# A change to a kernel

A Trainium2 kernel in raw Bass. Each change is traced through the code before it is run; then its result is given, and at the end why.

## The inputs

From the reference program:

~~~python
kernel_name = 'mk_dlrm_tower_d1_rec_r8_303dd6'
~~~

The reference program's inputs, by name, type and shape:

~~~text
dense_ctx: float32 [1024, 16]
ids: int32 [1024, 32]
tbl_0: float32 [12500, 64]
tbl_1: float32 [125000, 64]
tbl_2: float32 [1000, 64]
tbl_3: float32 [12500, 64]
tbl_4: float32 [12500, 64]
tbl_5: float32 [125000, 64]
tbl_6: float32 [12500, 64]
tbl_7: float32 [125000, 64]
tbl_8: float32 [1000, 64]
tbl_9: float32 [1000, 64]
tbl_10: float32 [1000, 64]
tbl_11: float32 [1000, 64]
tbl_12: float32 [1250, 64]
tbl_13: float32 [1000, 64]
tbl_14: float32 [1250, 64]
tbl_15: float32 [12500, 64]
tbl_16: float32 [1250, 64]
tbl_17: float32 [1000, 64]
tbl_18: float32 [12500, 64]
tbl_19: float32 [1250, 64]
tbl_20: float32 [12500, 64]
tbl_21: float32 [12500, 64]
tbl_22: float32 [1250, 64]
tbl_23: float32 [1000, 64]
tbl_24: float32 [1250, 64]
tbl_25: float32 [1250, 64]
tbl_26: float32 [1000, 64]
tbl_27: float32 [1000, 64]
tbl_28: float32 [1000, 64]
tbl_29: float32 [1000, 64]
tbl_30: float32 [1000, 64]
tbl_31: float32 [1000, 64]
W_top1: float32 [512, 512]
b_top1: float32 [512]
W_top2: float32 [512, 256]
b_top2: float32 [256]
W_top3: float32 [256, 1]
L0_rec_kernel: float32 [64, 496, 64]
~~~

## The kernel

This version passes the check below. Lines that stand in the diff are not repeated here, as marked.

~~~python
from contextlib import ExitStack
import numpy as np
# ... lines 3 to 9 stand in the diff
AX_X = mybir.AxisListType.X
P = 128
FIELDS = 32
EMBED = 64
BATCH = 1024
DENSE = 16
# ... lines 16 to 126 stand in the diff
        b1_sb = sb("b1_sb", [P, 4])
# ... lines 128 to 156 stand in the diff
        block = ctx.enter_context(nc.Block())
# ... lines 158 to 249 stand in the diff
                if step == 0:
                    last = nc.scalar.activation(h0_t[:], mlp_ps[:], ACT.Copy)
                elif step == 1:
                    for m in range(4):
                        last = nc.scalar.activation(h1_t[:, m], mlp_ps[:, m], ACT.Relu, bias=b1_sb[:, m:m + 1])
                elif step == 2:
# ... lines 256 to 408 stand in the diff
                                                    start=(c == 0), stop=(c == 3))
                elif step == 2:
                    for m in range(2):
                        for c in range(4):
                            last = nc.tensor.matmul(mlp_ps[:, m], w2_sb[:, c, m * P:(m + 1) * P], h1_t[:, c],
                                                    start=(c == 0), stop=(c == 3))
                else:
                    for c in range(2):
# ... lines 417 to 471 stand in the diff
        "w3": by_partition(inputs["W_top3"]),
        "ident": np.eye(P, dtype=np.float32),
        "pick": pick,
    }
    for f in range(FIELDS):
        arrays[f"tbl_{f}"] = np.asarray(inputs[f"tbl_{f}"])
    nc = bacc.Bacc("TRN2", target_bir_lowering=False, num_devices=1)
    ap = {n: nc.dram_tensor(n, a.shape, mybir.dt.from_np(a.dtype), kind="ExternalInput").ap()
          for n, a in arrays.items()}
    out = nc.dram_tensor("out", (1, BATCH), F32, kind="ExternalOutput").ap()
    build(nc, ap["ids"], [ap[f"tbl_{f}"] for f in range(FIELDS)], ap["k_pairs"], ap["dense"],
          ap["w1"], ap["b1"], ap["w2"], ap["b2"], ap["w3"], ap["ident"], ap["pick"], out)
    r = run_bass_kernel_spmd(nc, [arrays], core_ids=[0])
    return r.results[0]["out"].reshape(BATCH, 1)
~~~

## The check

Each version is built for the chip and then run in the instruction-level simulator with its race detector on. The run must end, and the outputs must be finite and agree with the reference within bounds. A version can fail by a data race, a semaphore race, a deadlock, NaN or inf, wrong values, a read of memory that it has not written, or a refusal by the build. The simulator fills memory that was never written with NaN and refuses most reads of bytes that still belong to an earlier tile. The race detector takes semaphore waits and drains, with what follows from them, as order. Queue order serves between TensorE's matmuls and transposes, except in the row-tile case below; on another engine it does not order a compute instruction's write after an earlier compute instruction's read, whatever the distance. It also counts as data races, when nothing orders them, two engines on one PSUM bank and 32-partition quadrant, reads included; two matmuls from different row tiles of one tiling mode into one bank and quadrant; and two Pool instructions in which different Q7 cores both read or both write the same 16 partitions, the cores being counted from each operand's start partition. A wait on an engine's compute instruction covers its earlier compute instructions. Most reads of SBUF or PSUM bytes last written under another tensor's name are refused, padding included.

## Change 1, to the kernel above

~~~diff
--- before.py
+++ after.py
@@ -3,7 +3,6 @@
 import concourse.bass as bass
 from concourse import mybir
 F32 = mybir.dt.float32
-F32R = mybir.dt.float32r
 I32 = mybir.dt.int32
 ALU = mybir.AluOpType
 ACT = mybir.ActivationFunctionType
@@ -16,111 +15,106 @@
 HID1, HID2 = 512, 256
 TILES = BATCH // P
 PAIRS = FIELDS * (FIELDS - 1) // 2
-BANK = 8
-FULL = 2 * BANK
-GROUP = 4
-GROUPS = FIELDS // GROUP
-AHEAD = 3
-DSLOTS = AHEAD + 1
-CHUNK = FULL
-CHUNKS = PAIRS // CHUNK
-USLOTS = 3
-PSLOTS = 4
-KSLOTS = PSLOTS * FULL // CHUNK
-TURNED_FIELDS = [18, 19, 22, 23, 26, 27, 30, 31]
-LOW = FULL // 2
-def pair(j, i):
-    return j * (j - 1) // 2 + i
+HALVES = 2
+SLOTS = 8
+BANK = SLOTS * EMBED
+GROUPS = 4
+GROUP = FIELDS // GROUPS
+GROUP_PAIRS = GROUP // 2
+def full(m, c):
+    return [(m, SLOTS * c, SLOTS, 0)]
+def ragged(a):
+    m, i = GROUP_PAIRS * a, SLOTS * a
+    return [(m + 1, i, 3, 0), (m + 2, i, 5, 3)], [(m, i, 1, 0), (m + 3, i, 7, 1)]
 def plan_blocks():
-    groups = []
-    for g in range(GROUPS):
-        fields = range(max(1, GROUP * g), GROUP * g + GROUP)
-        turned = [[(j, 0, FULL)] for j in fields if j in TURNED_FIELDS]
-        straight = [[(j, 0, FULL)] for j in fields if j >= FULL and j not in TURNED_FIELDS]
-        rest = [(j, FULL if j >= FULL else 0, j % FULL) for j in fields if j % FULL]
-        left = sum(n for _, _, n in rest)
-        bins = -(-left // FULL)
-        while rest:
-            width = max(w for n in range(len(rest) + 1) if (w := sum(n for _, _, n in rest[:n])) <= FULL)
-            if width == 0 or left - width > FULL * (bins - 1):
-                width = -(-left // bins)
-            block, room = [], width
-            while rest and room:
-                j, i, n = rest.pop(0)
-                take = min(n, room)
-                block.append((j, i, take))
-                room -= take
-                left -= take
-                if take < n:
-                    rest.insert(0, (j, i + take, n - take))
-            bins -= 1
-            straight.append(block)
-        blocks = []
+    blocks = []
+    for a in range(GROUPS):
+        x, y = ragged(a)
+        fulls = [full(GROUP_PAIRS * a + d, c) for d in range(GROUP_PAIRS) for c in range(a)]
+        if a < 2:
+            blocks += [(b, False) for b in [x, *fulls, y]]
+            continue
+        straight = [x, y] if a == 2 else [fulls.pop(), x, fulls.pop(), y]
+        if a == 2:
+            straight.insert(1, fulls.pop())
+            straight.insert(2, fulls.pop())
+        step = len(fulls) / len(straight)
         for n, b in enumerate(straight):
-            blocks.append(b)
-            blocks += turned[n * len(turned) // len(straight):(n + 1) * len(turned) // len(straight)]
-        groups.append(blocks)
-    return groups
-GROUP_BLOCKS = plan_blocks()
-BLOCKS = [b for g in GROUP_BLOCKS for b in g]
+            blocks += [(f, True) for f in fulls[round(n * step):round((n + 1) * step)]]
+            blocks.append((b, False))
+    return blocks
+PLAN = plan_blocks()
+BLOCKS = [b for b, _ in PLAN]
+TURNED = [t for _, t in PLAN]
 NB = len(BLOCKS)
-FIRST = [sum(len(b) for b in GROUP_BLOCKS[:g]) for g in range(GROUPS + 1)]
-WIDTH = [sum(n for _, _, n in b) for b in BLOCKS]
-TURNED = [b[0][0] in TURNED_FIELDS and b[0][1] == 0 for b in BLOCKS]
 NT = sum(TURNED)
 NS = NB - NT
-T_INDEX = [sum(TURNED[:k]) for k in range(NB)]
-S_INDEX = [k - T_INDEX[k] for k in range(NB)]
-COLUMN = [sum(w for w, t in zip(WIDTH[:k], TURNED) if not t) for k in range(NB)]
-STRAIGHT = PAIRS - NT * FULL
-SHARES = [0.44] * 4 + [0.5] * 4
-ON_ACT = [min(WIDTH[k] - 1, round(WIDTH[k] * SHARES[BLOCKS[k][-1][0] // GROUP])) for k in range(NB)]
-SUMS = NT * FULL // 2
+T_INDEX = [sum(TURNED[:n]) for n in range(NB)]
+S_INDEX = [n - T_INDEX[n] for n in range(NB)]
+GROUP_OF = [max(m for m, _, _, _ in b) // GROUP_PAIRS for b in BLOCKS]
+FIRST = [GROUP_OF.index(g) for g in range(GROUPS)]
+LOW = SLOTS // 2
+ON_DVE = 5
+USLOTS = 3
+SRING = 6
+TRING = 4
+EMBS = 3
+LAG = 3
+def places(n):
+    out = []
+    for half in range(HALVES):
+        for m, i0, w, at in BLOCKS[n]:
+            out += [(half * SLOTS + at + d, i0 + d, 2 * m + half) for d in range(w) if i0 + d < 2 * m + half]
+    return out
+def act_slots(n):
+    return [s for s, _, _ in places(n) if s < HALVES * SLOTS - ON_DVE]
+COLUMN = [sum(len(places(k)) for k in range(n) if not TURNED[k]) for n in range(NB)]
+STRAIGHT = sum(len(places(n)) for n in range(NB) if not TURNED[n])
+S_CHUNKS = (STRAIGHT + DENSE) // P
+T_CHUNKS = NT * HALVES * SLOTS // P
+CHUNKS = S_CHUNKS + T_CHUNKS
 QUAD = 32
-assert NB % USLOTS == 0 and 2 * NB % PSLOTS == 0
-assert SUMS == P // 2 and STRAIGHT + DENSE == 3 * P
-def product_slot(u, k):
-    return (u * NB + k) % PSLOTS
+SUMS = P // 2
+assert (STRAIGHT + DENSE) % P == 0 and (NT * HALVES * SLOTS) % P == 0 and CHUNKS == 4
+assert FIRST == sorted(FIRST) and all(not t for t in TURNED[:8])
 def sum_place(g):
-    return QUAD * (g % (P // QUAD)), g // (P // QUAD)
+    return g // SUMS, QUAD * (g % (P // QUAD)), g % SUMS // (P // QUAD)
+def pair_row(i, j):
+    return i * (2 * FIELDS - i - 1) // 2 + j - i - 1
 def w1_rows():
-    pairs = [(i, j) for k in range(NB) if not TURNED[k] for j, i0, n in BLOCKS[k] for i in range(i0, i0 + n)]
-    rows = [i * (2 * FIELDS - i - 1) // 2 + j - i - 1 for i, j in pairs]
+    rows = [pair_row(i, j) for n in range(NB) if not TURNED[n] for _, i, j in places(n)]
     rows += range(PAIRS, PAIRS + DENSE)
-    rows += [None] * P
-    for k in range(NB):
-        for i in range(FULL if TURNED[k] else 0):
-            quad, place = sum_place(T_INDEX[k] * LOW + i // 2)
-            j = BLOCKS[k][0][0]
-            rows[3 * P + quad + 2 * place + i % 2] = i * (2 * FIELDS - i - 1) // 2 + j - i - 1
+    rows += [None] * (T_CHUNKS * P)
+    for n in range(NB):
+        if TURNED[n]:
+            (m, i0, _, _), = BLOCKS[n]
+            for half in range(HALVES):
+                for d in range(SLOTS):
+                    chunk, quad, place = sum_place((T_INDEX[n] * HALVES + half) * LOW + d // 2)
+                    rows[(S_CHUNKS + chunk) * P + quad + 2 * place + d % 2] = pair_row(i0 + d, 2 * m + half)
     return rows
-MLP_PE_AT = {5: 0, 8: 1, 11: 2, 14: 3}
-MLP_ACT_AT = {4: 0, 7: 1, 10: 2, 13: 3}
+K_PER_LOAD = 2
 STEPS = 4
-TURN_AT = [0, 4, 8, 12, 17, 22, 27, 33]
-ROUND_AT = {max(k - 1, 0): g for g, k in enumerate(TURN_AT)}
-SPLIT_AT = {k + 1: g for g, k in enumerate(TURN_AT)}
-assert all(TURN_AT[g + 1] >= TURN_AT[g] + 2 for g in range(GROUPS - 1))
-assert all(FIRST[g] <= TURN_AT[g] + 1 < NB for g in range(GROUPS))
-EARLY_AT = {9: 0, 14: 1, 19: 2}
+MLP_PE_AT = {2: 0, 4: 1, 6: 2, 8: 3}
+MLP_ACT_AT = {1: 0, 3: 1, 5: 2, 7: 3}
+TURN_AT = {12: 0, 17: 1, 22: 2, 27: 3}
+COPY_AT = {13: 0, 18: 1, 23: 2, 28: 3}
 def build(nc, ids, tables, k_pairs, dense, w1, b1, w2, b2, w3, ident, pick, out):
     with ExitStack() as ctx:
         def sb(name, shape, dt=F32):
             return ctx.enter_context(nc.sbuf_tensor(name, shape, dt))
         def sem(name):
             return ctx.enter_context(nc.semaphore(name))
-        k_split = sb("k_split", [P, PAIRS * EMBED], F32R)
-        emb = [sb(f"emb{u}", [P, FIELDS * EMBED]) for u in range(2)]
-        split_t = sb("split_t", [P, 2, GROUP // 2, 2, P], F32R)
-        twice_t = sb("twice_t", [P, DSLOTS, GROUP // 2, 2, 2, P], F32R)
-        low_t = [sb(f"low_t{u}", [P, LOW, P]) for u in range(2)]
-        prod = sb("prod", [P, PSLOTS, FULL * EMBED])
-        k_raw = prod[0:EMBED].rearrange("p s (c n) -> p (s c) n", n=CHUNK * EMBED)
-        h0 = [sb(f"h0_{u}", [P, STRAIGHT + DENSE]) for u in range(2)]
+        k_sb = sb("k_sb", [P, NB * BANK])
+        emb = [sb(f"emb{u}", [P, FIELDS * EMBED]) for u in range(EMBS)]
+        emb_t = [sb(f"emb_t{u}", [P, FIELDS // 2, P]) for u in range(2)]
+        prod_s = [sb(f"prod_s{s}", [P, HALVES * BANK]) for s in range(SRING)]
+        prod_t = [sb(f"prod_t{s}", [P, HALVES * BANK]) for s in range(TRING)]
+        h0 = [sb(f"h0_{t}", [P, STRAIGHT + DENSE]) for t in range(TILES)]
         h0_t = sb("h0_t", [P, 4, P])
         h1_t = sb("h1_t", [P, 4, P])
         h2_t = sb("h2_t", [P, 2, P])
-        y_row = sb("y_row", [1, P])
+        y_row = sb("y_row", [1, BATCH])
         w1_sb = sb("w1_sb", [P, 4, HID1])
         w2_sb = sb("w2_sb", [P, 4, HID2])
         w3_sb = sb("w3_sb", [P, 2])
@@ -128,29 +122,23 @@
         b2_sb = sb("b2_sb", [P, 2])
         id_sb = sb("id_sb", [P, P])
         pick_sb = sb("pick_sb", [P, 62])
-        ids_all = sb("ids_all", [P, TILES, FIELDS], I32)
-        ids_now = [sb(f"ids_now{u}", [P, FIELDS], I32) for u in range(2)]
-        u_ps = [ctx.enter_context(nc.psum_tensor(f"u_ps{s}", [P, FULL * EMBED], F32)) for s in range(USLOTS)]
-        t_ps = ctx.enter_context(nc.psum_tensor("t_ps", [P, 512], F32))[:, 0:GROUP // 2 * P].rearrange(
-            "p (m b) -> p m b", b=P)
+        ids_sb = sb("ids_sb", [P, TILES, FIELDS], I32)
+        u_ps = [ctx.enter_context(nc.psum_tensor(f"u_ps{s}", [P, HALVES * BANK], F32)) for s in range(USLOTS)]
+        t_ps = ctx.enter_context(nc.psum_tensor("t_ps", [P, GROUP_PAIRS, P], F32))
         mlp_ps = ctx.enter_context(nc.psum_tensor("mlp_ps", [P, 4, P], F32))
         ids_loaded = sem("ids_loaded")
-        ids_copied = sem("ids_copied")
         id_loaded = sem("id_loaded")
         weights_loaded = sem("weights_loaded")
-        dense_loaded = [sem(f"dense_loaded{u}") for u in range(2)]
-        gathered = [[sem(f"gathered{u}_{g}") for g in range(GROUPS)] for u in range(2)]
-        k_loaded = [sem(f"k_loaded{s}") for s in range(KSLOTS)]
-        k_hi_done = sem("k_hi_done")
-        k_lo_done = sem("k_lo_done")
+        dense_loaded = sem("dense_loaded")
+        gathered = [[sem(f"gathered{b}_{g}") for g in range(GROUPS)] for b in range(EMBS)]
+        k_loaded = [sem(f"k_loaded{c}") for c in range(NB // K_PER_LOAD)]
         transposed = sem("transposed")
-        hi_done = sem("hi_done")
-        lo_done = sem("lo_done")
-        doubled = [sem(f"doubled{s}") for s in range(DSLOTS)]
+        copied = sem("copied")
         u_ready = sem("u_ready")
         multiplied = sem("multiplied")
         summed_v = sem("summed_v")
         summed_a = sem("summed_a")
+        picked = sem("picked")
         mlp_mm = sem("mlp_mm")
         mlp_out = sem("mlp_out")
         stored = sem("stored")
@@ -158,92 +146,49 @@
         @block.gpsimd
         def _(pool):
             pool.wait_ge(ids_loaded, 16)
-            copies_register = pool.alloc_register("copies")
-            def tile(t, u):
-                copies = t + 1
-                if not isinstance(t, int):
-                    pool.reg_mov(copies_register, t + 1)
-                    copies = pool.snap(copies_register)
-                nc.gpsimd.tensor_copy(ids_now[u][:], ids_all[:, t, :]).then_inc(ids_copied, 1)
-                pool.wait_ge(ids_loaded, 16)
-                pool.wait_ge(ids_copied, copies)
+            for t in range(TILES):
+                if t >= EMBS:
+                    pool.wait_ge(multiplied, (t - EMBS + 1) * NB)
                 for f in range(FIELDS):
                     nc.gpsimd.indirect_dma_start(
-                        emb[u][:, f * EMBED:(f + 1) * EMBED], None, tables[f],
-                        bass.IndirectOffsetOnAxis(ap=ids_now[u][:, f:f + 1], axis=0),
-                    ).then_inc(gathered[u][f // GROUP], 16)
-            tile(0, 0)
-            tile(1, 1)
-            with pool.Fori(1, TILES // 2) as it:
-                for u in range(2):
-                    t = 2 * it + u
-                    pool.wait_ge(multiplied, (t - 1) * NB)
-                    tile(t, u)
+                        emb[t % EMBS][:, f * EMBED:(f + 1) * EMBED], None, tables[f],
+                        bass.IndirectOffsetOnAxis(ap=ids_sb[:, t, f:f + 1], axis=0),
+                    ).then_inc(gathered[t % EMBS][f // GROUP], 16)
         @block.sync
         def _(sp):
-            sp.dma_start(ids_all[:], ids.rearrange("(t p) f -> p t f", p=P)).then_inc(ids_loaded, 16)
+            sp.dma_start(ids_sb[:], ids.rearrange("(t p) f -> p t f", p=P)).then_inc(ids_loaded, 16)
             sp.dma_start(id_sb[:], ident).then_inc(id_loaded, 16)
-            sp.dma_start(pick_sb[:], pick).then_inc(id_loaded, 16)
-            def double(t, g):
-                sp.wait_ge(lo_done, t * GROUPS + g + 1)
-                for parity in range(2):
-                    for half in range(2):
-                        sp.dma_start(
-                            twice_t[half * EMBED:(half + 1) * EMBED, g % DSLOTS, :, parity].bitcast(F32),
-                            split_t[parity * EMBED:(parity + 1) * EMBED, g % 2].bitcast(F32),
-                        ).then_inc(doubled[g % DSLOTS], 16)
-            def load_dense(t, u):
-                sp.dma_start(h0[u][:, STRAIGHT:], dense[bass.ts(t, P), :]).then_inc(dense_loaded[u], 16)
-            def tile(t, u, last=False):
-                for g in range(GROUPS):
-                    if g + AHEAD < GROUPS:
-                        double(t, g + AHEAD)
-                    elif not last:
-                        double(t + 1, g + AHEAD - GROUPS)
-                    if g == 1:
-                        load_dense(t, u)
-            for c in range(CHUNKS):
-                if c >= KSLOTS:
-                    sp.wait_ge(k_lo_done, c - KSLOTS + 1)
-                sp.dma_start(
-                    k_raw[:, c % KSLOTS], k_pairs[:, c * CHUNK * EMBED:(c + 1) * CHUNK * EMBED],
-                ).then_inc(k_loaded[c % KSLOTS], 16)
-                if c - KSLOTS in EARLY_AT:
-                    double(0, EARLY_AT[c - KSLOTS])
+            for c in range(NB // K_PER_LOAD):
+                cols = slice(c * K_PER_LOAD * BANK, (c + 1) * K_PER_LOAD * BANK)
+                sp.dma_start(k_sb[:, cols], k_pairs[:, cols]).then_inc(k_loaded[c], 16)
+                if c == 3:
+                    sp.dma_start(pick_sb[:], pick).then_inc(id_loaded, 16)
+            for t in range(TILES):
+                sp.dma_start(h0[t][:, STRAIGHT:], dense[bass.ts(t, P), :]).then_inc(dense_loaded, 16)
             sp.dma_start(w1_sb[:], w1.rearrange("(c p) n -> p c n", p=P)).then_inc(weights_loaded, 16)
             sp.dma_start(w2_sb[:], w2.rearrange("(c p) n -> p c n", p=P)).then_inc(weights_loaded, 16)
             sp.dma_start(w3_sb[:], w3).then_inc(weights_loaded, 16)
             sp.dma_start(b1_sb[:], b1).then_inc(weights_loaded, 16)
             sp.dma_start(b2_sb[:], b2).then_inc(weights_loaded, 16)
-            tile(0, 0)
-            with sp.Fori(1, TILES - 1, 2) as t1:
-                for d in range(2):
-                    tile(t1 + d, (1 + d) % 2)
-            tile(TILES - 1, (TILES - 1) % 2, last=True)
+            for t in range(TILES):
+                sp.wait_ge(mlp_out, STEPS * (t + 1))
+                sp.dma_start(out[:, bass.ts(t, P)], y_row[:, bass.ts(t, P)]).then_inc(stored, 16)
             sp.wait_ge(stored, 16 * TILES)
         @block.scalar
         def _(act):
-            act.sem_inc(mlp_out, 1)
-            def round_k(c):
-                act.wait_ge(k_loaded[c % KSLOTS], 16 * (c // KSLOTS + 1))
-                nc.scalar.activation(
-                    k_split[0:EMBED, c * CHUNK * EMBED:(c + 1) * CHUNK * EMBED], k_raw[:, c % KSLOTS], ACT.Copy,
-                ).then_inc(k_hi_done, 1)
-            def round_group(t, g, u, reused=True):
+            def copy_group(t, g):
                 act.wait_ge(transposed, t * GROUPS + g + 1)
-                if reused:
-                    before = g - 2 if g >= 2 else g - 2 + GROUPS
-                    turn = (t if g >= 2 else t - 1) * (GROUPS // DSLOTS) + before // DSLOTS
-                    act.wait_ge(doubled[before % DSLOTS], 64 * (turn + 1))
-                if g < LOW // (GROUP // 2):
-                    nc.scalar.activation(low_t[u][:, g * GROUP // 2:(g + 1) * GROUP // 2], t_ps, ACT.Copy)
-                nc.scalar.activation(split_t[:, g % 2, :, 0], t_ps, ACT.Copy).then_inc(hi_done, 1)
-            def sum_block(t, u, k):
-                act.wait_ge(multiplied, t * NB + k + 1)
-                for n in range(ON_ACT[k]):
-                    product = prod[:, product_slot(u, k), n * EMBED:(n + 1) * EMBED]
-                    last = nc.scalar.activation(product, product, ACT.Copy,
-                                                accum_out=h0[u][:, COLUMN[k] + n:COLUMN[k] + n + 1])
+                if t >= 2:
+                    act.wait_ge(multiplied, (t - 1) * NB)
+                nc.scalar.activation(emb_t[t % 2][:, g * GROUP_PAIRS:(g + 1) * GROUP_PAIRS], t_ps[:], ACT.Copy,
+                                     ).then_inc(copied, 1)
+            def sum_block(t, n):
+                act.wait_ge(multiplied, t * NB + n + 1)
+                product = prod_s[(t * NS + S_INDEX[n]) % SRING]
+                for at, s in enumerate(act_slots(n)):
+                    slot = product[:, s * EMBED:(s + 1) * EMBED]
+                    column = COLUMN[n] + at
+                    last = nc.scalar.activation(slot, slot, ACT.Copy, accum_out=h0[t][:, column:column + 1])
                 last.then_inc(summed_a, 1)
             def mlp_step(t, step):
                 act.wait_ge(mlp_mm, STEPS * t + step + 1)
@@ -256,153 +201,121 @@
                     for m in range(2):
                         last = nc.scalar.activation(h2_t[:, m], mlp_ps[:, m], ACT.Relu, bias=b2_sb[:, m:m + 1])
                 else:
-                    act.wait_ge(stored, 16 * t)
-                    last = nc.scalar.activation(y_row[:], mlp_ps[0:1, 0], ACT.Copy)
+                    last = nc.scalar.activation(y_row[:, bass.ts(t, P)], mlp_ps[0:1, 0], ACT.Copy)
                 last.then_inc(mlp_out, 1)
-                if step == STEPS - 1:
-                    act.wait_ge(mlp_out, STEPS * t + STEPS + 1)
-                    act.dma_start(out[:, bass.ts(t, P)], y_row[:]).then_inc(stored, 16)
-            def tile(t, u, first=False, last=False):
-                for g in range(GROUPS):
-                    for k in range(FIRST[g], FIRST[g + 1]):
-                        if not first and k in MLP_ACT_AT:
-                            mlp_step(t - 1, MLP_ACT_AT[k])
-                        if k in ROUND_AT:
-                            ahead = ROUND_AT[k] + AHEAD
-                            if ahead < GROUPS:
-                                round_group(t, ahead, u)
-                            elif not last:
-                                round_group(t + 1, ahead - GROUPS, 1 - u)
-                        if not TURNED[k]:
-                            sum_block(t, u, k)
-            for c in range(CHUNKS):
-                round_k(c)
-                if c in EARLY_AT:
-                    round_group(0, EARLY_AT[c], 0, reused=EARLY_AT[c] >= 2)
-            tile(0, 0, first=True)
-            act.wait_ge(weights_loaded, 80)
-            with act.Fori(1, TILES - 1, 2) as t1:
-                for d in range(2):
-                    tile(t1 + d, (1 + d) % 2)
-            tile(TILES - 1, (TILES - 1) % 2, last=True)
+            for t in range(TILES):
+                if t == 1:
+                    act.wait_ge(weights_loaded, 80)
+                for n in range(NB):
+                    if t > 0 and n in MLP_ACT_AT:
+                        mlp_step(t - 1, MLP_ACT_AT[n])
+                    if t == 0 and n in FIRST:
+                        copy_group(0, FIRST.index(n))
+                    if t + 1 < TILES and n in COPY_AT:
+                        copy_group(t + 1, COPY_AT[n])
+                    if not TURNED[n]:
+                        sum_block(t, n)
             for step in range(STEPS):
                 mlp_step(TILES - 1, step)
         @block.vector
         def _(dve):
-            def split_k(c):
-                cols = slice(c * CHUNK * EMBED, (c + 1) * CHUNK * EMBED)
-                dve.wait_ge(k_hi_done, c + 1)
-                nc.vector.tensor_tensor(k_split[EMBED:P, cols], k_raw[:, c % KSLOTS],
-                                        k_split[0:EMBED, cols].bitcast(F32), ALU.subtract).then_inc(k_lo_done, 1)
-            def split_group(t, g):
-                dve.wait_ge(hi_done, t * GROUPS + g + 1)
-                nc.vector.tensor_tensor(split_t[:, g % 2, :, 1], t_ps,
-                                        split_t[:, g % 2, :, 0].bitcast(F32), ALU.subtract).then_inc(lo_done, 1)
-            def multiply(t, u, k):
-                dve.wait_ge(u_ready, t * NB + k + 1)
-                before, turn = (k - PSLOTS, t) if k >= PSLOTS else (k - PSLOTS + NB, t - 1)
-                if not TURNED[before] and not (k < PSLOTS and isinstance(t, int) and t == 0):
-                    dve.wait_ge(summed_a, turn * NS + S_INDEX[before] + 1)
-                    dve.wait_ge(summed_v, turn * NS + S_INDEX[before] + 1)
-                product = prod[:, product_slot(u, k)]
-                if TURNED[k]:
-                    last = nc.vector.tensor_tensor(product, u_ps[k % USLOTS][:],
-                                                   low_t[u][:].rearrange("p m b -> p (m b)"), ALU.mult)
-                at = 0
-                for j, i, n in BLOCKS[k] if not TURNED[k] else ():
-                    cols = slice(at * EMBED, (at + n) * EMBED)
-                    last = nc.vector.tensor_tensor(product[:, cols], u_ps[k % USLOTS][:, cols],
-                                                   emb[u][:, i * EMBED:(i + n) * EMBED], ALU.mult)
-                    at += n
+            def multiply(t, n):
+                dve.wait_ge(u_ready, t * NB + n + 1)
+                u = u_ps[(t * NB + n) % USLOTS][:].rearrange("p (h x) -> p h x", h=HALVES)
+                if TURNED[n]:
+                    at = t * NT + T_INDEX[n]
+                    if at >= TRING:
+                        dve.wait_ge(picked, at - TRING + 1)
+                    (_, i0, _, _), = BLOCKS[n]
+                    low = emb_t[t % 2][:, i0 // 2:i0 // 2 + LOW, :].rearrange("p k b -> p (k b)")
+                    last = nc.vector.tensor_tensor(
+                        prod_t[at % TRING][:].rearrange("p (h x) -> p h x", h=HALVES), u,
+                        low.unsqueeze(1).to_broadcast([P, HALVES, BANK]), ALU.mult)
+                else:
+                    at = t * NS + S_INDEX[n]
+                    if at >= SRING:
+                        dve.wait_ge(summed_a, at - SRING + 1)
+                        dve.wait_ge(summed_v, at - SRING + 1)
+                    product = prod_s[at % SRING][:].rearrange("p (h x) -> p h x", h=HALVES)
+                    for _, i0, w, s in BLOCKS[n]:
+                        cols = slice(s * EMBED, (s + w) * EMBED)
+                        low = emb[t % EMBS][:, i0 * EMBED:(i0 + w) * EMBED]
+                        last = nc.vector.tensor_tensor(
+                            product[:, :, cols], u[:, :, cols],
+                            low.unsqueeze(1).to_broadcast([P, HALVES, w * EMBED]), ALU.mult)
                 last.then_inc(multiplied, 1)
-            def sum_block(t, u, k):
-                dve.wait_ge(multiplied, t * NB + k + 1)
-                product = prod[:, product_slot(u, k), ON_ACT[k] * EMBED:WIDTH[k] * EMBED]
-                nc.vector.tensor_reduce(h0[u][:, COLUMN[k] + ON_ACT[k]:COLUMN[k] + WIDTH[k]],
-                                        product.rearrange("p (n e) -> p n e", e=EMBED), AX_X, ALU.add,
+            def sum_block(t, n):
+                dve.wait_ge(multiplied, t * NB + n + 1)
+                product = prod_s[(t * NS + S_INDEX[n]) % SRING]
+                cols = slice((HALVES * SLOTS - ON_DVE) * EMBED, HALVES * SLOTS * EMBED)
+                column = COLUMN[n] + len(act_slots(n))
+                nc.vector.tensor_reduce(h0[t][:, column:column + ON_DVE],
+                                        product[:, cols].rearrange("p (n e) -> p n e", e=EMBED), AX_X, ALU.add,
                                         ).then_inc(summed_v, 1)
-            def tile(t, u, last=False):
-                for g in range(GROUPS):
-                    for k in range(FIRST[g], FIRST[g + 1]):
-                        if k in SPLIT_AT:
-                            ahead = SPLIT_AT[k] + AHEAD
-                            if ahead < GROUPS:
-                                split_group(t, ahead)
-                            elif not last:
-                                split_group(t + 1, ahead - GROUPS)
-                        multiply(t, u, k)
-                        if k > 0 and not TURNED[k - 1]:
-                            sum_block(t, u, k - 1)
+            for t in range(TILES):
+                for n in range(NB):
+                    multiply(t, n)
+                    if n > 0 and not TURNED[n - 1]:
+                        sum_block(t, n - 1)
                 if not TURNED[NB - 1]:
-                    sum_block(t, u, NB - 1)
-            for c in range(CHUNKS):
-                split_k(c)
-                if c in EARLY_AT:
-                    split_group(0, EARLY_AT[c])
-            dve.wait_ge(k_lo_done, CHUNKS)
-            tile(0, 0)
-            with dve.Fori(1, TILES - 1, 2) as t1:
-                for d in range(2):
-                    tile(t1 + d, (1 + d) % 2)
-            tile(TILES - 1, (TILES - 1) % 2, last=True)
+                    sum_block(t, NB - 1)
         @block.tensor
         def _(pe):
-            def transpose_group(t, g, u):
-                turn = (t // 2 if isinstance(t, int) else (t - u) // 2) + 1
-                pe.wait_ge(gathered[u][g], 16 * GROUP * turn)
-                if g > 0 or not isinstance(t, int) or t > 0:
-                    pe.wait_ge(lo_done, t * GROUPS + g)
-                for m in range(GROUP // 2):
-                    f = GROUP * g + 2 * m
-                    last = nc.tensor.transpose(t_ps[:, m], emb[u][:, f * EMBED:(f + 2) * EMBED], id_sb[:])
+            def transpose_group(t, g):
+                pe.wait_ge(gathered[t % EMBS][g], 16 * GROUP * (t // EMBS + 1))
+                if t > 0 or g > 0:
+                    pe.wait_ge(copied, t * GROUPS + g)
+                for d in range(GROUP_PAIRS):
+                    m = GROUP_PAIRS * g + d
+                    last = nc.tensor.transpose(t_ps[:, d], emb[t % EMBS][:, 2 * m * EMBED:(2 * m + 2) * EMBED], id_sb[:])
                 last.then_inc(transposed, 1)
-            def block_u(t, k):
-                if k >= USLOTS or not isinstance(t, int) or t > 0:
-                    pe.wait_ge(multiplied, t * NB + k + 1 - USLOTS)
-                at = 0
-                for j, i, n in BLOCKS[k]:
-                    slot = j // GROUP % DSLOTS
-                    if TURNED[k]:
-                        for m in range(LOW):
-                            for part in range(2):
+            def block_u(t, n):
+                at = t * NB + n
+                pe.wait_ge(copied, t * GROUPS + GROUP_OF[n] + 1)
+                if at >= USLOTS:
+                    pe.wait_ge(multiplied, at - USLOTS + 1)
+                if t == 0:
+                    pe.wait_ge(k_loaded[n // K_PER_LOAD], 16)
+                u = u_ps[at % USLOTS]
+                for m, _, w, s in BLOCKS[n]:
+                    if TURNED[n]:
+                        for d in range(LOW):
+                            for half in range(HALVES):
+                                rows = slice(half * EMBED, (half + 1) * EMBED)
                                 last = nc.tensor.matmul(
-                                    u_ps[k % USLOTS][:, m * P:(m + 1) * P],
-                                    k_split[:, pair(j, 2 * m) * EMBED:pair(j, 2 * m + 2) * EMBED],
-                                    twice_t[:, slot, j % GROUP // 2, j % 2, part],
-                                    start=(part == 0), stop=(part == 1))
+                                    u[:, half * BANK + d * P:half * BANK + (d + 1) * P],
+                                    k_sb[rows, n * BANK + d * P:n * BANK + (d + 1) * P],
+                                    emb_t[t % 2][rows, m], start=True, stop=True)
                         continue
-                    done = 0
-                    while done < n:
-                        m = min(n - done, BANK - (at + done) % BANK)
-                        dst = u_ps[k % USLOTS][:, (at + done) * EMBED:(at + done + m) * EMBED]
-                        src = k_split[:, (pair(j, i) + done) * EMBED:(pair(j, i) + done + m) * EMBED]
-                        for part in range(2):
-                            last = nc.tensor.matmul(dst, twice_t[:, slot, j % GROUP // 2, j % 2, part], src,
-                                                    start=(part == 0), stop=(part == 1))
-                        done += m
-                    at += n
+                    for half in range(HALVES):
+                        rows = slice(half * EMBED, (half + 1) * EMBED)
+                        last = nc.tensor.matmul(
+                            u[:, half * BANK + s * EMBED:half * BANK + (s + w) * EMBED],
+                            emb_t[t % 2][rows, m],
+                            k_sb[rows, n * BANK + s * EMBED:n * BANK + (s + w) * EMBED], start=True, stop=True)
                 last.then_inc(u_ready, 1)
-            def sum_turned(t, u, k):
-                if T_INDEX[k] == 0:
-                    pe.wait_ge(mlp_out, STEPS * t + 1)
-                pe.wait_ge(multiplied, t * NB + k + 1)
-                for m in range(LOW):
-                    quad, place = sum_place(T_INDEX[k] * LOW + m)
-                    last = nc.tensor.matmul(mlp_ps[quad:quad + QUAD, 3],
+            def pick_sums(t, n):
+                if T_INDEX[n] == 0 and t > 0:
+                    pe.wait_ge(mlp_out, STEPS * t)
+                pe.wait_ge(multiplied, t * NB + n + 1)
+                product = prod_t[(t * NT + T_INDEX[n]) % TRING]
+                for d in range(HALVES * LOW):
+                    chunk, quad, place = sum_place(T_INDEX[n] * HALVES * LOW + d)
+                    last = nc.tensor.matmul(mlp_ps[quad:quad + QUAD, S_CHUNKS + chunk],
                                             pick_sb[:, 30 - 2 * place:62 - 2 * place],
-                                            prod[:, product_slot(u, k), m * P:(m + 1) * P],
+                                            product[:, d * P:(d + 1) * P],
                                             start=(place == 0), stop=(place == QUAD // 2 - 1))
-            def mlp_step(t, u, step):
-                if step > 0:
-                    pe.wait_ge(mlp_out, STEPS * t + step + 1)
+                last.then_inc(picked, 1)
+            def mlp_step(t, step):
                 if step == 0:
                     pe.wait_ge(summed_v, (t + 1) * NS)
                     pe.wait_ge(summed_a, (t + 1) * NS)
-                    turn = (t // 2 if isinstance(t, int) else (t - u) // 2) + 1
-                    pe.wait_ge(dense_loaded[u], 16 * turn)
-                    for c in range(3):
-                        last = nc.tensor.transpose(mlp_ps[:, c], h0[u][:, c * P:(c + 1) * P], id_sb[:])
-                elif step == 1:
+                    for c in range(S_CHUNKS):
+                        last = nc.tensor.transpose(mlp_ps[:, c], h0[t][:, c * P:(c + 1) * P], id_sb[:])
+                    last.then_inc(mlp_mm, 1)
+                    return
+                pe.wait_ge(mlp_out, STEPS * t + step)
+                if step == 1:
                     for m in range(4):
                         for c in range(4):
                             last = nc.tensor.matmul(mlp_ps[:, m], w1_sb[:, c, m * P:(m + 1) * P], h0_t[:, c],
@@ -417,55 +330,48 @@
                         last = nc.tensor.matmul(mlp_ps[0:1, 0], w3_sb[:, c:c + 1], h2_t[:, c],
                                                 start=(c == 0), stop=(c == 1))
                 last.then_inc(mlp_mm, 1)
-            def tile(t, u, first=False, last=False):
-                for g in range(GROUPS):
-                    for k in range(FIRST[g], FIRST[g + 1]):
-                        if not first and k in MLP_PE_AT:
-                            mlp_step(t - 1, 1 - u, MLP_PE_AT[k])
-                        if k == FIRST[g]:
-                            pe.wait_ge(doubled[g % DSLOTS], 64 * (t * (GROUPS // DSLOTS) + g // DSLOTS + 1))
-                        block_u(t, k)
-                        if k >= USLOTS and TURNED[k - USLOTS]:
-                            sum_turned(t, u, k - USLOTS)
-                        elif k < USLOTS and not first and TURNED[k - USLOTS + NB]:
-                            sum_turned(t - 1, 1 - u, k - USLOTS + NB)
-                        if k in TURN_AT:
-                            ahead = TURN_AT.index(k) + AHEAD
-                            if ahead < GROUPS:
-                                transpose_group(t, ahead, u)
-                            elif not last:
-                                transpose_group(t + 1, ahead - GROUPS, 1 - u)
             pe.wait_ge(id_loaded, 32)
-            for g in range(AHEAD):
-                transpose_group(0, g, 0)
-            pe.wait_ge(k_lo_done, CHUNKS)
-            tile(0, 0, first=True)
-            pe.wait_ge(weights_loaded, 80)
-            with pe.Fori(1, TILES - 1, 2) as t1:
-                for d in range(2):
-                    tile(t1 + d, (1 + d) % 2)
-            tile(TILES - 1, (TILES - 1) % 2, last=True)
-            for k in range(NB - USLOTS, NB):
-                if TURNED[k]:
-                    sum_turned(TILES - 1, (TILES - 1) % 2, k)
+            for t in range(TILES):
+                if t == 1:
+                    pe.wait_ge(weights_loaded, 80)
+                    pe.wait_ge(dense_loaded, 16 * TILES)
+                for n in range(NB):
+                    if t > 0 and n in MLP_PE_AT:
+                        mlp_step(t - 1, MLP_PE_AT[n])
+                    if t == 0 and n in FIRST:
+                        transpose_group(0, FIRST.index(n))
+                    block_u(t, n)
+                    if n >= LAG and TURNED[n - LAG]:
+                        pick_sums(t, n - LAG)
+                    elif n < LAG and t > 0 and TURNED[n - LAG + NB]:
+                        pick_sums(t - 1, n - LAG + NB)
+                    if t + 1 < TILES and n in TURN_AT:
+                        transpose_group(t + 1, TURN_AT[n])
+            for n in range(NB - LAG, NB):
+                if TURNED[n]:
+                    pick_sums(TILES - 1, n)
             for step in range(STEPS):
-                mlp_step(TILES - 1, (TILES - 1) % 2, step)
+                mlp_step(TILES - 1, step)
 def by_partition(v):
     return np.ascontiguousarray(np.asarray(v).reshape(-1, P).T)
+def k_by_block(k):
+    order = np.full((HALVES, NB, SLOTS), PAIRS)
+    for n in range(NB):
+        for s, i, j in places(n):
+            order[s // SLOTS, n, s % SLOTS] = pair_row(i, j)
+    padded = np.concatenate([k, np.zeros((EMBED, 1, EMBED), k.dtype)], axis=1)
+    return np.concatenate([padded[:, order[half].reshape(-1)].reshape(EMBED, -1) for half in range(HALVES)])
 def kernel(**inputs):
     import concourse.bacc as bacc
     from concourse.bass_utils import run_bass_kernel_spmd
-    order = [i * (2 * FIELDS - i - 1) // 2 + j - i - 1 for j in range(FIELDS) for i in range(j)]
-    w1 = np.asarray(inputs["W_top1"])
-    k = np.asarray(inputs["L0_rec_kernel"])
     pick = np.zeros((P, 62), np.float32)
     pick[:EMBED, 30] = 1
     pick[EMBED:, 31] = 1
     arrays = {
         "ids": np.asarray(inputs["ids"]),
-        "k_pairs": np.ascontiguousarray(k[:, order, :]).reshape(EMBED, PAIRS * EMBED),
+        "k_pairs": np.ascontiguousarray(k_by_block(np.asarray(inputs["L0_rec_kernel"]))),
         "dense": np.asarray(inputs["dense_ctx"]),
-        "w1": w1[w1_rows()],
+        "w1": np.asarray(inputs["W_top1"])[w1_rows()],
         "b1": by_partition(inputs["b_top1"]),
         "w2": np.asarray(inputs["W_top2"]),
         "b2": by_partition(inputs["b_top2"]),
~~~

### Trace

1. The hunks in order.
- Constants: float32r, CHUNK, DSLOTS and the rest go. HALVES=2, SLOTS=8, BANK=512, GROUPS=4, GROUP=8, GROUP_PAIRS=4 come in.
- `plan_blocks`, `places`, `act_slots`, `w1_rows`: new block shapes and column orders.
- Schedules: `MLP_PE_AT`, `MLP_ACT_AT`, `TURN_AT = {12: 0, 17: 1, 22: 2, 27: 3}`, `COPY_AT = {13: 0, 18: 1, 23: 2, 28: 3}`.
- Buffers: k_sb, three emb, two emb_t, prod_s (6), prod_t (4), eight h0, longer y_row, ids_sb; PSUM u_ps x3, t_ps, mlp_ps.
- Semaphores: ids_copied, k_hi_done, k_lo_done, hi_done, lo_done and doubled go; copied and picked arrive; dense_loaded becomes single.
- Pool, SP, ACT, DVE and PE streams are rewritten without runtime loops.
- Host side: `k_by_block` replaces the pair order.

2. The plan, by hand. a=0: x, y, no fulls: 2 blocks. a=1: 4 fulls: 6 blocks. a=2: 8 fulls, two popped into straight [x, p, p, y], 6 turned: 10 blocks. a=3: 12 fulls, two popped, 10 turned: 14 blocks. So NB=32, NT=16, NS=16. Each x has 2+4+3+5=14 pairs and each y has 0+6+1+7=14. Straight pairs are 496-256=240, plus 16 dense = 256, so S_CHUNKS=2 and T_CHUNKS=2; CHUNKS==4 holds. Blocks 0-1 are group 0, 2-7 group 1, 8-17 group 2, 18-31 group 3, so `FIRST = [GROUP_OF.index(g) ...]` is [0, 2, 8, 18]. The first eight blocks are straight. The asserts hold.

3. Space. k_sb 65536, emb 24576, emb_t 16384, prod_s 24576, prod_t 16384, h0 8192, h0_t/h1_t/h2_t 5120, y_row 4096, w1 and w2 12288, the rest under 2 KiB: about 179000 bytes per partition, well below roughly 208 KiB. PSUM: u_ps takes 3 x 2 banks, t_ps one, mlp_ps one: 8 banks exactly.

4. Do matmuls of different row tiles share a bank? In `block_u`, `rows = slice(half * EMBED, (half + 1) * EMBED)` gives row starts 0 and 64, and the destination starts at `half * BANK`, 512 fp32. Half 0 stays in the slot's first bank and half 1 in its second. mlp_ps and t_ps receive 128-row matmuls only. Closed.

5. Does a turned block compute the right thing? The stationary `k_sb[rows, ...]` holds two slots of 64 columns, and the moving `emb_t[t % 2][rows, m]` is field 2m+half. Output partitions are (parity, e'), matching `emb_t[:, i0 // 2 + d]`. `pick_sb[:, 30 - 2 * place:62 - 2 * place]` puts the two sums at rows 2*place and 2*place+1, which `w1_rows` mirrors. Values agree.

6. Accumulation in mlp_ps: `sum_place` gives chunk g//64, four quadrants, places 0-15. Chunk 0 finishes before chunk 1 starts. The Trainium skill's PSUM page says a first matmul clears the bits over the whole bank in the quadrants written, so a transpose between picks would do damage. Step 0 of the MLP comes at n=2 of the next tile; the picks for blocks 29 and 30 come at n=0 and n=1, and block 31 is the straight y. No pick follows into that group. Closed.

7. Reduction split: DVE sums slots 11-15. In x and y all of half 1 is valid, so the five columns after `len(act_slots(n))` match `places`. The padded slots hold k=0, are finite and are never summed. ACT writes in place only slots below 11, disjoint from the DVE read.

8. Buffer reuse. emb: Pool waits `multiplied, (t - EMBS + 1) * NB`, covering tile t-3, and multiplied follows u_ready. emb_t: ACT waits `(t - 1) * NB`, covering tile t-2. prod_s: both summed semaphores; prod_t: picked. Each refers to the preceding holder. Gather counts of 16*8 per turn are the full sum, so a wait passes only when all eight have landed.

9. Now t_ps, one buffer for every group of every tile. PE: `pe.wait_ge(copied, t * GROUPS + g)` before a transpose group; ACT: `act.wait_ge(transposed, t * GROUPS + g + 1)` before a copy. This assumes the groups go in order 0,1,2,3 of tile 0, then 0 of tile 1. Is that the issue order? In tile 0, `if t == 0 and n in FIRST` places tile 0's groups at n=0, 2, 8, 18. In the same tile, `if t + 1 < TILES and n in TURN_AT` places tile 1's groups at n=12, 17, 22, 27.

10. The run at t=0 on PE. n=0: group 0, no wait; ACT copies, copied=1. n=2: group 1 waits copied>=1; copied becomes 2. n=8: group 2 waits copied>=2; copied becomes 3. Blocks 8-12 need copied>=3 and proceed. After block_u(0,12) and the pick of block 9, PE meets `transpose_group(1, 0)`: gathered[1][0] reaches 128, then `wait_ge(copied, 4)`. The count is 3. The fourth increment is the copy of tile 0's group 3, whose transpose PE issues only at n=18, behind this wait.

11. Could ACT supply the fourth increment anyway? ACT reaches n=13 of tile 0 and runs `copy_group(t + 1, COPY_AT[n])`, waiting `transposed >= 1 * 4 + 0 + 1 = 5`. Three transposes have been signalled. Its own group 3 copy is at n=18, also behind, and would need transposed>=4. No other line increments copied. PE and ACT stop permanently, independent of timing. DVE then waits for u_ready of block 13.

12. Steady tiles, briefly. For t>=1 all tile t groups were copied in tile t-1, so `wait_ge(copied, (t+1)*4)` is met and n=12/13 alternate properly. MLP steps at PE 2/4/6/8 and ACT 1/3/5/7 need only u_ps and ring slots released earlier. The trouble is confined to the first tile, where FIRST[3]=18 exceeds 12.

13. Weighing: before n=12 of tile 0, the traced accesses are ordered and space and operands fit. The certain fault is the wait for copied>=4 at n=12 of tile 0. The forecast is a deadlock between PE and ACT, before any output is stored.

Verdict before the run: it deadlocks (chance of passing: 3 in 100).

### Result

The version deadlocked.

~~~text
DeadlockException: Deadlock detected!
simulate(): machine quiescent with 27 timeline(s) still parked — deadlock:
  core 0 I-2532: parked on SemWait { wait: SyncWait { sync_type: semaphore, id: 134, ant_name: Some("u_ready"), wait_mode: sem_ge_imm, wait_value: Some(14), wait_reg: None }, receive_overhead_ns: 7 }
  core 0 I-343: parked on SemWait { wait: SyncWait { sync_type: semaphore, id: 135, ant_name: Some("multiplied"), wait_mode: sem_ge_imm, wait_value: Some(32), wait_reg: None }, receive_overhead_ns: 8 }
  core 0 I-3804: parked on SemWait { wait: SyncWait { sync_type: semaphore, id: 133, ant_name: Some("copied"), wait_mode: sem_ge_imm, wait_value: Some(4), wait_reg: None }, receive_overhead_ns: 29 }
[cut]
~~~

## Trying a fix

Step 10 found it: copied >= 4 is PE's wait in `transpose_group(1, 0)`; u_ready >= 14 is DVE at block 13; multiplied >= 32 is Pool before tile 3. Tile 1's transposes and copies must follow those of group 3 at n=18. The rest is cut.

~~~diff
--- before.py
+++ after.py
@@ -98,6 +98,6 @@
 MLP_PE_AT = {2: 0, 4: 1, 6: 2, 8: 3}
 MLP_ACT_AT = {1: 0, 3: 1, 5: 2, 7: 3}
-TURN_AT = {12: 0, 17: 1, 22: 2, 27: 3}
-COPY_AT = {13: 0, 18: 1, 23: 2, 28: 3}
+TURN_AT = {19: 0, 22: 1, 25: 2, 28: 3}
+COPY_AT = {20: 0, 23: 1, 26: 2, 29: 3}
 def build(nc, ids, tables, k_pairs, dense, w1, b1, w2, b2, w3, ident, pick, out):
     with ExitStack() as ctx:
~~~

PE now issues tile 0's group 3 at n=18 and tile 1's group 0 at n=19; ACT copies at n=18 and n=20, so both counts follow group order. Each later copy needs only a transpose issued one block earlier, and PE waits only for a copy two blocks behind. Buffers and space are unchanged. The ring, pick and MLP waits also close by count; the remaining risk is a fault after block 13, which has not yet run. Chance of passing: 90 in 100.

The patched version passed the check.

The run confirms that no wait is left unmet and, in the simulator only (the patched version was not run on a chip), that values agree. It cures the fault. Later tiles give up their earlier prefetch slots from n=12; moving only tile 0's group 3 ahead of n=12 could keep them, untested. The forecast's "PE waits only for a copy two blocks behind" is false: at n=19 of tile 0 PE waits for the copy at n=18.

## Why change 1 failed

A count on a handed-over buffer such as `copied, t * GROUPS + g` names a particular copy only if both engines issue the groups in the order that the count assumes. Before the change one schedule gave that order: the prologue turned the first `AHEAD` groups of tile 0, and `TURN_AT.index(k) + AHEAD` then ran through groups 3 to 7 of the tile and on into groups 0 to 2 of the next. The change split this into two placements, `FIRST` for tile 0 and `TURN_AT` for the next tile, and they crossed. By the code a chip would hang too: each engine has its own instruction stream, and no other instruction increments copied.

The trace in hindsight. Steps 9 and 10 decided it, on the group order in tile 0, and step 11 ruled out help from ACT. Recounted and right: 2, 6, 10 and 14 blocks, NB 32, NT 16, NS 16, FIRST [0, 2, 8, 18], 240 straight pairs. The patched version's pass settles, for the simulator, the space, bank, accumulation and reuse doubts of steps 3 to 8, since the repair leaves those lines alone. Step 12 names too few waits for the MLP steps: they also wait for the tile's sums, and for one another through `mlp_mm` and `mlp_out`; the pass shows these met. No step rested on left-out lines. No second fault showed.

To carry over. When one buffer is handed over by counts computed from tile and group, write out each engine's issue order for the first tile, where prologue work and prefetch for the next tile share a loop, and check that the counts rise in that order.
